# A change to a kernel

A Trainium2 kernel in raw Bass. Each change is traced through the code before it is run; then its result is given, and at the end why.

## The inputs

The reference program's inputs, by name, type and shape:

~~~text
x: float32 [1250, 768]
src: int32 [21250]
dst: int32 [21250]
edge_weight1: float32 [21250, 1]
L0_gnn_W_ah: float32 [768, 768]
L0_gnn_b_ah: float32 [768]
L0_gnn_W0: float32 [768, 768]
L0_gnn_a_src0: float32 [4, 192]
L0_gnn_a_dst0: float32 [4, 192]
L0_gnn_b0: float32 [768]
L0_gnn_W1: float32 [768, 768]
L0_gnn_a_src1: float32 [4, 192]
L0_gnn_a_dst1: float32 [4, 192]
L0_gnn_b1: float32 [768]
L0_gnn_W2: float32 [768, 768]
L0_gnn_a_src2: float32 [4, 192]
L0_gnn_a_dst2: float32 [4, 192]
L0_gnn_b2: float32 [768]
L0_gnn_W_out: float32 [2304, 768]
L0_gnn_b_out: float32 [768]
L0_mix_w_qkv: float32 [2304, 768]
L0_mix_w_proj: float32 [768, 768]
L0_mix_b_proj: float32 [768]
L0_mix_proj_mat: float32 [256, 64]
L0_ffn_switch_w: float32 [768, 8]
L0_ffn_switch_b: float32 [8]
L0_ffn_w1: float32 [8, 768, 384]
L0_ffn_b1: float32 [8, 384]
L0_ffn_w2: float32 [8, 384, 768]
L0_ffn_b2: float32 [8, 768]
~~~

## The kernel

This version passes the check below. Parts that the changes do not touch are left out, as marked.

~~~python
import itertools
from contextlib import ExitStack
import concourse.bass as bass
from concourse import mybir
ALU = mybir.AluOpType
ACT = mybir.ActivationFunctionType
AX = mybir.AxisListType
F32 = mybir.dt.float32
BF16 = mybir.dt.bfloat16
I32 = mybir.dt.int32
U32 = mybir.dt.uint32
U16 = mybir.dt.uint16
N, D, E = 1250, 768, 21250
P = 128
NT = -(-N // P)
KD = D // 128
LAYERS, GH, GC = 3, 4, 192
LH = LAYERS * GH
# ... lines 19 to 21 left out
HEADS, HD, FEATS = 12, 64, 256
# ... lines 23 to 27 left out
RATIO = FEATS ** -0.5
# ... lines 29 to 33 left out
EP = 125
CHUNKS = E // EP
TABLES = 2
# ... lines 37 to 42 left out
TURN = 32
WIDE = D + 8
BIG = 3e38
# ... lines 46 to 52 stand in the diff
ITEMS = 2 * SPLITS
HROWS = D // 2
# ... lines 55 to 62 left out
def rows(t):
    return min(P, N - t * P)
def at(t):
    return slice(t * P, t * P + rows(t))
# ... lines 67 to 72 stand in the diff
    for i in range(n + max(lag for lag, _ in stages)):
        for lag, stage in stages:
            if 0 <= i - lag < n:
                yield from stage(i - lag)
        for _ in range(ticks):
            yield None
def paced(*tracks):
    live = [[iter(steps), rate, 0.0] for steps, rate in tracks]
    while live:
        for track in list(live):
            track[2] += track[1]
            while track[2] >= 1:
                track[2] -= 1
                for step in track[0]:
                    if step is None:
                        break
                    yield step
                else:
                    live.remove(track)
# ... lines 92 to 104 stand in the diff
                yield "a_in", l + 1
            if 0 <= t - 2 < KD and l + 1 < LAYERS:
                yield "w_part", KD * (l + 1) + t - 2
            if l + 1 == LAYERS:
                if 0 <= t - 1 < KD:
                    yield "w_load", 24 + t - 1
                if 0 <= t - 2 < KD:
                    yield "w_split", 24 + t - 2
            yield "h", NT * l + t
            yield None
    yield "as_rows", 0
    yield None
def key_steps():
    for i in range(GROUPS):
        if i == 0:
            yield "keys_turn", 0
        if i + 1 < GROUPS:
            yield "keys_turn", i + 1
        yield "same", i
# ... lines 124 to 150 stand in the diff
        for half in range(2):
            yield "v", 2 * t + half
            yield None
        if t >= NT - 2:
            yield "w_load", 30 + t - NT + 2
# ... lines 156 to 209 left out
def attention_steps(done):
    def edge_z(i):
# ... lines 212 to 216 left out
    def of_half(name):
        def stage(i):
# ... lines 219 to 232 left out
def mix_steps(done):
# ... lines 234 to 240 left out
    def of(*names):
        def stage(n):
# ... lines 243 to 247 left out
    def of_two(name):
        def stage(n):
# ... lines 250 to 275 left out
def row_block(block):
    def whole(*names):
        def stage(i):
# ... lines 279 to 358 left out
class Waits:
    def __init__(self, engine, signals):
        self.engine, self.signals, self.passed = engine, signals, {}
    def wait_ge(self, name, value):
        if self.passed.get(name, 0) < value:
# ... lines 364 to 370 stand in the diff
tab_in0 tab_in1 counted count_copied count_turned absent_in ab_in0 ab_in1 edge_max shift_v shift_turned
shift_out node_bias node_out0 node_out1 mix_bias_in x_biased b1_in bo_in switch_in w1_in0
w1_in1 w1_in2 w1_in3 w1_in4 w2_in0 w2_in1 w2_in2 w2_in3 w2_in4 b2_in0 b2_in1 b2_in2 mixed_in0 mixed_in1 x2 x2_norm
x2_root xf_ready f_hi route_v route_exp rank_turned rank_rows ranks beat slotted rows_out map_mm mapped own own_out base_in0 base_in1 base_in2 base_in3 ended slots_in0 slots_in1
slots_in2 slots_in3 slots_turned slots_hi slots_lo gelu out2_mm expert_row expert_out0 expert_out1 expert_out2
expert_out3 iotas iota_f keys_turned ident_half k_in0
# ... lines 377 to 383 stand in the diff
    "row_in1": ("w_in1", 224), "x_again0": ("a_in1", 32), "x_again1": ("w_in2", 224), "mixed_out0": ("h_out0", 160),
    "mixed_out1": ("h_out1", 160),
    "dash_mm": ("x1_mm", 18), "out_mm": ("h_mm", 60), "row_turned": ("turned", 20), "row_mm": ("v_mm", 20),
    "gather_mm": ("qk_mm", 36), "acc_done": ("norm_mm", 36), "feat_used": ("top_mm", 60),
    "f_turned": ("count_turned", 20), "logit_mm": ("as_turned", 10), "hid_mm": ("asd_in", 30),
    "mix_exp": ("x1_relu", 18), "edge_exp": ("h_hi", 30), "acc_copied": ("qk_hi", 36), "att_scaled": ("x1_hi", 18),
    "out_hi": ("w_hi", 42), "row_hi": ("turned_hi", 20), "context_in": ("count_copied", 10), "edge_w": ("x1_lo", 18),
    "q_max": ("turned_lo", 20), "q_feat": ("qk_lo", 36), "out_lo": ("w_lo", 42),
    "row_lo": ("xn_ready", 10), "node_inv": ("wa_sum", 36), "att_inv": ("k_max", 60), "row_sum": ("h_set", 6),
}
def program(nc, x, src_rows, dst_rows, src_cols, dst_cols, W_ah, b_ah, Wg, a_src, a_dst, bg, W_out, b_out,
            wT_qkv, wT_proj, b_proj, projT, switch_w, switch_b, w1, b1_cols, w2, b2, out):
    ctx = ExitStack()
    with ctx:
        T, V, A, G = nc.tensor, nc.vector, nc.scalar, nc.gpsimd
        sem = {name: ctx.enter_context(nc.semaphore(name)) for name in SIGNALS}
        sem.update({name: sem[first] for name, (first, _) in TAKEN_OVER.items()})
# ... lines 401 to 403 left out
        tables = [dram(f"table{i}", (N * N + EP, 1), U16) for i in range(TABLES)]
# ... lines 405 to 415 left out
        cursor = [base]
        def size(shape, dt):
            n = {F32: 4, BF16: 2, I32: 4, U32: 4, U16: 2}[dt]
            for s in shape[1:]:
                n *= s
            return -(-n // 32) * 32
        def put(name, shape, dt=F32):
            t = nc.alloc_sbuf_tensor_at(name, shape, dt, offset=cursor[0])
            cursor[0] += size(shape, dt)
            return t
        r_zero = cursor[0] + 512
        ident, zero, ones, halves = put("ident", [128, 128]), put("zero", [128, D]), put("ones", [128, 128]), put("halves", [128, 2])
        asd = put("asd", [P, NT, 8 * LAYERS])
        r_spent = cursor[0]
        as_low = put("as_low", [P, NT, LH])
        diag, k_shift = put("diag", [P, 2, NT, HEADS]), put("k_shift", [P, NT, HEADS])
        feats = [put(f"feats_{p}", [128, 2 * FEATS], BF16) for p in ("hi", "lo")]
        m_col, eps = put("m_col", [P, LH, NT]), put("eps", [P, 1])
# ... lines 434 to 437 left out
        cursor[0] = over
# ... lines 439 to 443 left out
        place, amount16 = put("place", [EP, CHUNKS], U32), put("amount16", [EP, CHUNKS], U16)
        spare_i, spare = put("spare_i", [EP, 1], I32), put("spare", [EP, 1])
        assert cursor[0] <= after_count
        cursor[0] = over
# ... lines 448 to 461 left out
        assert cursor[0] <= after_count
# ... lines 463 to 469 stand in the diff
        assert cursor[0] <= r_b
        cursor[0] = r_a
# ... lines 472 to 474 left out
        cursor[0] = r_a
# ... lines 476 to 479 left out
        cursor[0] = r_a
# ... lines 481 to 483 left out
        cursor[0] = r_b
# ... lines 485 to 487 left out
        cursor[0] = r_b
        base_row = [put(f"base_row{i}", [P, D]) for i in range(4)]
        cursor[0] = r_b
        xnT = [put(f"xnT_{p}", [128, KD, N], BF16) for p in ("hi", "lo")]
        assert cursor[0] <= r_c
        cursor[0] = r_b
# ... lines 494 to 498 left out
        cursor[0] = r_b
# ... lines 500 to 503 left out
        cursor[0] = r_c
        wg = [[put(f"wg{i}_{p}", [128, KD, WIDE], BF16) for p in ("hi", "lo")] for i in range(2)]
        r_d = cursor[0]
        cursor[0] = r_c
# ... lines 508 to 512 left out
        cursor[0] = r_c
# ... lines 514 to 516 left out
        cursor[0] = r_c
# ... lines 518 to 522 left out
        cursor[0] = r_c
# ... lines 524 to 526 left out
        cursor[0] = r_c
# ... lines 528 to 530 left out
        cursor[0] = r_d
        stage = [put(f"stage{i}", [128, WIDE]) for i in range(3)]
        r5 = cursor[0]
        xn = [put(f"xn{i}", [P, D]) for i in range(2)]
# ... lines 535 to 538 left out
        stats = put("stats1", [P, NT, 16])
        after = cursor[0]
        cursor[0] = r5
# ... lines 542 to 547 left out
        r_e = max(after, cursor[0])
        cursor[0] = r_d
        sT_low = put("sT_low", [128, KD // 2, SLOTS])
        after_features = cursor[0]
        cursor[0] = r_d
        w_o.insert(0, [put(f"w_o0_{p}", [128, KD, D], BF16) for p in ("hi", "lo")])
        assert cursor[0] <= after_features
        cursor[0] = r_d
# ... lines 556 to 561 left out
        cursor[0] = r_d
# ... lines 563 to 566 left out
        cursor[0] = r_d
# ... lines 568 to 573 left out
        cursor[0] = after_features
        hb1 = put("hb1", [P, NT, HW])
        rb1 = [put(f"shift_b1{j}", [P, N]) for j in range(2)]
        assert cursor[0] <= r_e
        cursor[0] = r_e
# ... lines 579 to 584 stand in the diff
        cursor[0] = after_features
        w1s.append(put("w1_1", [128, KD, F]))
        w2s.append(put("w2_1", [128, KF, D]))
# ... lines 588 to 591 left out
        cursor[0] = r_f
        att = [put("att0", [P, NT, 128]), att1]
        cursor[0] = r_f
        st2 = [put(f"st2_{i}", [128, D]) for i in range(2)]
        shift = put("shift", [P, NT, TURN])
        shift_t = put("shift_t", [P, NT, TURN])
        mz, ms = put("mz", [P, NT, GH]), put("ms", [P, NT, GH])
        r_g = cursor[0]
        ab = [put(f"ab{i}", [P, N]) for i in range(2)]
# ... lines 601 to 606 stand in the diff
        orow = [put(f"orow{i}", [128, D]) for i in range(2)]
        assert cursor[0] <= r_g
        cursor[0] = r_turned
        orow += [put(f"orow{i}", [128, D]) for i in (2, 3)]
        cursor[0] = r_g
        bo = put("bo", [P, D])
        cursor[0] = r_g
# ... lines 614 to 616 left out
        cursor[0] = r_spent
        hT = [put(f"hT{i}", [128, KF, CAP]) for i in range(2)]
        assert cursor[0] <= over
        cursor[0] = r_zero
# ... lines 621 to 623 left out
        def ident_of(t):
            return ident[0:rows(t), 0:rows(t)]
# ... lines 626 to 631 stand in the diff
            if j < 24:
                l, k = divmod(j - 6, KD)
                return Wg[l][k * 128:(k + 1) * 128, :]
            if j < 30:
                k = j - 24
                return wT_qkv[k * 128:(k + 1) * 128, 2 * D:3 * D]
            n = j - 30
            c = (1 - n % 2) * D + (n // 2) * 128
            return wT_qkv[:, c:c + 128].rearrange("(k p) c -> p k c", p=128)
# ... lines 641 to 647 stand in the diff
            if j < 30:
                return buf[:, 0:D], [w[:, j - 24, :] for w in wv]
            return buf[:, 0:D].rearrange("p (k c) -> p k c", k=KD), [w[:, :, :] for w in wq[(j - 30) % 2]]
# ... lines 651 to 681 left out
        def tensor_program(engine):
# ... lines 683 to 687 left out
            def keys_turn(i):
                pe.wait_ge("pool_set", 2)
                pe.wait_ge("keys", 1)
                pe.wait_ge("same_key", KEYS_TURNED * (i - 1))
# ... lines 692 to 696 left out
            def turn(t):
                R = rows(t)
                pe.wait_ge("pool_set", 2)
                pe.wait_ge("xn_ready", t + 1)
                for g in range(2):
                    i = 2 * t + g
                    pe.wait_ge("turned_lo", i - 1)
                    for k in range(3):
                        kk = 3 * g + k
                        ins = T.transpose(bank[6 + i % 2][:, k * P:k * P + R], xn[t % 2][0:R, kk * 128:(kk + 1) * 128],
# ... lines 707 to 716 stand in the diff
                    ins = three(bank[n % 4][:, 0:c1 - c0], [w[:, k, ms] for w in wg[0]],
                                [v[:, k, c0:c1] for v in xnT], k == 0, k == KD - 1)
                ins.then_inc(sem["x1_mm"], 1)
            def h(i):
                l, t = divmod(i, NT)
                R = rows(t)
                pe.wait_ge("x1_lo", NC * KD)
                for half in range(2):
                    n = 2 * i + half
                    r = NC * KD + n
                    if n < 4:
                        pe.wait_ge("x1_relu", r - 3)
# ... lines 729 to 734 left out
                    for k in range(KD):
                        pe.wait_ge("w_lo", KD * (l + 1) + k + 1)
# ... lines 737 to 758 left out
            def qk(m, part):
                n = m // NC
                c0, c1 = chunk(m)
# ... lines 762 to 771 left out
            def norms(m):
                c0, c1 = chunk(m)
# ... lines 774 to 811 left out
            def gather(i):
                lh, half, pair = item(i)
                H = i // SPLITS
# ... lines 815 to 980 left out
            mine = dict(keys_turn=keys_turn, turn=turn, x1=x1, h=h, as_rows=as_rows_, v=v, qk=qk, norms=norms, k_top=k_top, top_turn=top_turn, top_spread=top_spread,
# ... lines 982 to 984 left out
            for name, *where in ORDER:
                if name in mine:
                    mine[name](*where)
        def vector_program(engine):
            ve = Waits(engine, sem)
            V.memset(zero[:, :], 0.0).then_inc(sem["set_up"], 1)
            V.memset(ones[:, :], 1.0).then_inc(sem["set_up"], 1)
            for rest in (asd, diag, m_col, shift):
                V.memset(rest[:], 0.0)
            V.memset(eps[:, :], EPS)
            V.memset(stats[:, :, :], 1.0).then_inc(sem["set_up"], 1)
            def keys(_):
                ve.wait_ge("edge_cols_in", 32)
                V.scalar_tensor_tensor(key_c[:, :], cols[0][:, :], float(N), cols[1][:, :], ALU.mult,
# ... lines 999 to 1018 stand in the diff
                V.reciprocal(r, u).then_inc(sem["ln_stat"], 1)
                ve.wait_ge("ln_stat", n + 2)
                V.tensor_tensor(u, v, r, ALU.mult).then_inc(sem["ln_stat"], 1)
                ve.wait_ge("ln_stat", n + 3)
                V.tensor_tensor(u, u, r, ALU.mult).then_inc(sem["ln_stat"], 1)
                ve.wait_ge("ln_stat", n + 4)
# ... lines 1025 to 1036 stand in the diff
                    i = 2 * t + g
                    ks = slice(3 * g, 3 * g + 3)
                    ps = bank[6 + i % 2][:, 0:3 * P].rearrange("p (k n) -> p k n", k=3)[:, :, 0:R]
                    ve.wait_ge("turned_hi", i + 1)
# ... lines 1041 to 1050 stand in the diff
                    ve.wait_ge("h_set", i + 1)
                    V.memset(b[:, :, GC:GC + 1], 1.0).then_inc(sem["h_set"], 1)
            def w_part(p):
                l, k = divmod(p, KD)
                j = 6 + p
                buf = stage[j % 3]
                ve.wait_ge(f"w_in{j % 3}", 16 * (j // 3 + 1))
                ve.wait_ge(f"a_in{l % 2}", 32 * (l // 2 + 1))
                for s in range(2):
                    n = 2 * p + s
                    ve.wait_ge("wa_sum", n - 1)
                    for hh in range(GH):
                        hs = slice(hh * GC, (hh + 1) * GC)
                        c = D + 4 * s + hh
                        ins = V.tensor_tensor_reduce(out=wa_tmp[n % 2][:, hs], in0=buf[:, hs],
                                                     in1=a_row[l % 2][s][:, hs], scale=1.0, scalar=0.0, op0=ALU.mult,
                                                     op1=ALU.add, accum_out=buf[:, c:c + 1])
# ... lines 1068 to 1074 stand in the diff
                                ALU.subtract).then_inc(sem["x1_lo"], 1)
            def h(i):
                l, t = divmod(i, NT)
# ... lines 1078 to 1081 left out
                ve.wait_ge("h_set", 6)
# ... lines 1083 to 1085 left out
                V.tensor_copy(asd[0:R, t, 8 * l:8 * l + 8], b[0:R, HROWS:HROWS + 8]).then_inc(sem["asd_in"], 1)
            def as_rows_(_):
                for t in range(NT):
                    R = rows(t)
                    ve.wait_ge("as_turned", t + 1)
                    V.tensor_copy(as_row_sb[:, at(t)], bank[6 + t % 2][0:8 * LAYERS, 0:R]).then_inc(sem["as_row"], 1)
                ve.wait_ge("asd_in", NT * LAYERS)
                for l in range(LAYERS):
                    V.tensor_scalar(as_low[:, :, 4 * l:4 * l + 4], asd[:, :, 8 * l:8 * l + 4], SLOPE - 1.0, None,
                                    ALU.mult).then_inc(sem["as_low_in"], 1)
            def same_(i):
                ve.wait_ge("keys", 2)
                ve.wait_ge("keys_turned", i + 1)
                for c in range(KEYS_TURNED * i, min(KEYS_TURNED * (i + 1), CHUNKS)):
                    j = c % KEYS_TURNED
                    ve.wait_ge("same_key", c - 1)
                    V.scalar_tensor_tensor(same[c % 2][:, :], bank[4 + i % 2][0:EP, j * EP:(j + 1) * EP],
                                           key_c[:, c:c + 1], later[:, :], ALU.is_equal, ALU.mult,
                                           accum_out=amount[:, c:c + 1]).then_inc(sem["same_key"], 1)
            def place_(q):
                cs = slice(q * CP, min((q + 1) * CP, CHUNKS))
                ve.wait_ge("same_key", cs.stop)
                V.tensor_scalar(moved[:, cs], key_c[:, cs], spare[:, 0:1], None, ALU.subtract).then_inc(sem["keys"], 1)
                V.scalar_tensor_tensor(amount16[:, cs], amount[:, cs], LATER, amount[:, cs], ALU.is_lt, ALU.mult)
                ve.wait_ge("keys", 2 + 2 * q + 1)
                V.scalar_tensor_tensor(moved[:, cs], amount[:, cs], LATER, moved[:, cs], ALU.is_lt,
                                       ALU.mult).then_inc(sem["keys"], 1)
                ve.wait_ge("keys", 2 + 2 * q + 2)
                V.tensor_scalar(place[:, cs], moved[:, cs], spare[:, 0:1], None, ALU.add).then_inc(sem["placed"], 1)
# ... lines 1115 to 1124 left out
            def qk_split(m):
                c0, c1 = chunk(m)
# ... lines 1127 to 1130 left out
            def norms(m):
                n = m // NC
                which, pair = 1 - n % 2, n // 2
                c0, c1 = chunk(m)
                t0 = c0 // P
# ... lines 1136 to 1177 left out
            def edge_max(i):
# ... lines 1179 to 1183 left out
                V.tensor_tensor_reduce(out=junk[0:R, :], in0=ab[lh % 2][0:R, :], in1=absent[0:R, t, :],
                                       scale=1.0, scalar=-BIG, op0=ALU.add, op1=ALU.max,
# ... lines 1186 to 1206 left out
            def edge_z(i):
# ... lines 1208 to 1220 left out
                ins.then_inc(sem["edge_z"], 1)
# ... lines 1222 to 1228 left out
            def finish(H):
# ... lines 1230 to 1309 left out
            def new_x(t):
                R = rows(t)
                st = stats3[0:R, t, :]
# ... lines 1313 to 1391 left out
            def ranked(_):
# ... lines 1393 to 1415 left out
                for a, of_token in enumerate((idx[:, :], pm[:, 1, :])):
                    V.tensor_tensor(in_tile[:, :, a * SLOT_TILES:(a + 1) * SLOT_TILES], on_tile[:, :, :],
                                    of_token.unsqueeze(2).broadcast_to([P, NT, SLOT_TILES]),
                                    ALU.mult).then_inc(sem["slotted"], 1)
                V.tensor_tensor(pm[:, 5, :], pm[:, 4, :], pm[:, 1, :], ALU.mult).then_inc(sem["slotted"], 1)
                ve.wait_ge("slotted", 11)
                V.tensor_tensor(pm[:, 6, :], pm[:, 1, :], pm[:, 5, :], ALU.subtract).then_inc(sem["slotted"], 1)
# ... lines 1423 to 1440 left out
            def expert_out(e):
                ve.wait_ge(f"b2_in{e % 3}", 16 * (e // 3 + 1))
                for part, (r0, r1) in enumerate(PARTS):
# ... lines 1444 to 1452 left out
                    ve.wait_ge("expert_row", 2 * j + 2)
                    ve.wait_ge(f"base_in{j % 4}", 16 * (j // 4 + 1))
# ... lines 1455 to 1461 stand in the diff
                        x_bias=x_bias, row_split=row_split, row_add=row_add,
                        expert_setup=expert_setup, new_x=new_x, new_norm=new_norm, logits=logits, route=route,
                        rank=rank, ranked=ranked, mapped=mapped, own=own_, slots_turn=slots_turn,
                        expert_out=expert_out)
            for name, *where in ORDER:
                if name in mine:
                    mine[name](*where)
        def scalar_program(engine):
            se = Waits(engine, sem)
# ... lines 1471 to 1480 stand in the diff
                    i = 2 * t + g
                    se.wait_ge("turned", i + 1)
                    A.activation(xnT[0][:, 3 * g:3 * g + 3, at(t)],
                                 bank[6 + i % 2][:, 0:3 * P].rearrange("p (k n) -> p k n", k=3)[:, :, 0:R],
                                 ACT.Copy).then_inc(sem["turned_hi"], 1)
            def w_split(j):
                buf, parts = w_views(j)
                se.wait_ge(f"w_in{j % 3}", 16 * (j // 3 + 1))
                if 24 <= j < 30:
                    se.wait_ge("h_mm", 2 * NT * (LAYERS - 1))
                if j >= 32:
                    se.wait_ge("qk_mm", NC * (j - 31))
                if j == 30:
                    se.wait_ge("feats_hi", 1)
                A.activation(parts[0], buf, ACT.Copy).then_inc(sem["w_hi"], 1)
            def w_part(p):
                l = p // KD
                buf, parts = w_views(6 + p)
                if l == 1:
                    se.wait_ge("x1_mm", NC * KD)
                if l == 2:
                    se.wait_ge("h_mm", 2 * NT)
# ... lines 1503 to 1509 stand in the diff
                se.wait_ge("x1_mm", n + 1)
                se.wait_ge("x1_lo", n - 1)
                A.activation(f, bank[n % 4][:, 0:c1 - c0], ACT.Relu, bias=b_col[:, m:m + 1]).then_inc(sem["x1_relu"], 1)
                se.wait_ge("x1_relu", n + 1)
                A.activation(x1T[0][:, m, c0:c1], f, ACT.Copy).then_inc(sem["x1_hi"], 1)
            def h(i):
                l, t = divmod(i, NT)
                R = rows(t)
                se.wait_ge("h_set", 6)
# ... lines 1519 to 1524 left out
            def feats_in(_):
                se.wait_ge("feats_in", 32)
                A.activation(feats[0][:, :], pf[:, :], ACT.Copy).then_inc(sem["feats_hi"], 1)
# ... lines 1528 to 1537 left out
            def qk_split(m):
                n = m // NC
                c0, c1 = chunk(m)
# ... lines 1541 to 1543 left out
                A.activation(sq[m % 3][:, 0:c1 - c0], b, ACT.Square).then_inc(sem["qk_square"], 1)
# ... lines 1545 to 1577 left out
            def exps(pair, kind, t):
# ... lines 1579 to 1586 left out
                for hh in range(2):
                    bias = (k_shift[0:R, t, 2 * pair + hh:2 * pair + hh + 1] if kind == "k"
# ... lines 1589 to 1608 left out
            def context_(pair):
                se.wait_ge("feat_used", dash_of(pair, "k", NT - 1) + 1)
                se.wait_ge("out_mm", NT * pair)
                A.activation(context[:, :, :, :],
                             bank[7][:, 0:MT * 2 * (HD + 1)].rearrange("p (m h d) -> p m h d", m=MT, h=2), ACT.Copy,
                             scale=RATIO * RATIO).then_inc(sem["context_in"], 1)
# ... lines 1615 to 1642 left out
            def new_norm(t):
                se.wait_ge("x2_norm", 6 * t + 1)
                A.activation(stats3[:, t, 15:16], stats3[:, t, 13:14], ACT.Sqrt).then_inc(sem["x2_root"], 1)
# ... lines 1646 to 1653 left out
            def route(t):
                R = rows(t)
                se.wait_ge("route_v", ROUTE_STEPS * t + 3)
                A.activation(ex[0:R, t, :], ex[0:R, t, :], ACT.Exp).then_inc(sem["route_exp"], 1)
# ... lines 1658 to 1670 left out
            def hidden(e):
                se.wait_ge("b1_in", 16)
                se.wait_ge("out2_mm", 4 * (e - 1))
                for f in range(KF):
                    i = KF * e + f
# ... lines 1676 to 1682 stand in the diff
                        slots_turn=slots_turn, hidden=hidden)
            for name, *where in ORDER:
                if name in mine:
                    mine[name](*where)
        def gpsimd_program(engine):
            ge = Waits(engine, sem)
            G.memset(ident[:, :], 0.0).then_inc(sem["pool_set"], 1)
            ge.wait_ge("pool_set", 1)
            G.affine_select(out=ident[:, :], in_=ident[:, :], compare_op=ALU.not_equal, fill=1.0, base=0,
                            pattern=[[-1, 128]], channel_multiplier=1).then_inc(sem["pool_set"], 1)
            G.memset(later[:, :], 1.0).then_inc(sem["pool_set"], 1)
            ge.wait_ge("pool_set", 3)
            G.affine_select(out=later[:, :], in_=later[:, :], compare_op=ALU.is_ge, fill=LATER, base=0,
# ... lines 1696 to 1710 stand in the diff
                                pattern=[[0, 1]], channel_multiplier=-1).then_inc(sem["pool_set"], 1)
# ... lines 1712 to 1717 stand in the diff
                for c in range(q * CP, min((q + 1) * CP, CHUNKS)):
                    i = c % TABLES
                    ge.wait_ge(f"scatter{i}", 16 * (c // TABLES))
                    G.indirect_dma_start(tables[i], bass.IndirectOffsetOnAxis(place[:, c:c + 1], axis=0),
                                         amount16[:, c:c + 1], None, compute_op=ALU.add).then_inc(sem[f"scatter{i}"], 16)
            def finish(H):
                lh, half = divmod(H, 2)
                nb = node[half]
                ge.wait_ge(f"bg_in{lh % 2}", 16 * (lh // 2 + 1))
                ge.wait_ge("node_inv", 2 * H + 2)
# ... lines 1728 to 1733 left out
                ge.wait_ge("node_scaled", H + 1)
# ... lines 1735 to 1739 left out
            def expert_setup(_):
                ge.wait_ge("node_out0", 16 * LH)
                ge.wait_ge("node_out1", 32 * LH)
                G.iota(iota8i[:, :], pattern=[[1, EXPERTS]], base=0, channel_multiplier=0).then_inc(sem["iotas"], 1)
                G.iota(idx_i[:, :], pattern=[[P, NT]], base=0, channel_multiplier=1).then_inc(sem["iotas"], 1)
                G.iota(iota_i[:, :], pattern=[[1, WIDEST]], base=0, channel_multiplier=0).then_inc(sem["iotas"], 1)
                G.memset(earlier[:, :], 1.0).then_inc(sem["pool_set"], 1)
                ge.wait_ge("pool_set", 9)
                G.affine_select(out=earlier[:, :], in_=earlier[:, :], compare_op=ALU.is_gt, fill=0.0, base=0,
                                pattern=[[-1, P]], channel_multiplier=1).then_inc(sem["pool_set"], 1)
            def slots_in(j):
                n = slots_of(j)[2]
                ge.wait_ge("rows_out", 32 * NT)
                ge.wait_ge("mapped", 1)
                ge.wait_ge("slots_turned", 2 * (j - 3))
# ... lines 1755 to 1757 left out
            def base_in(j):
                n = slots_of(j)[2]
                ge.wait_ge("own_out", 16 * NT)
                ge.wait_ge("ended", j - 3)
# ... lines 1762 to 1764 left out
            def expert_out(e):
                for j in range(2 * e, 2 * e + 2):
                    n = slots_of(j)[2]
                    ge.wait_ge("mapped", 2)
                    ge.wait_ge("ended", j + 1)
# ... lines 1770 to 1776 stand in the diff
                    mine[name](*where)
        def sync_program(engine):
            sy = Waits(engine, sem)
            S = nc.sync
# ... lines 1781 to 1792 stand in the diff
                    if ahead < KD * LAYERS:
                        w_load(6 + ahead)
            def a_in(l):
                sy.wait_ge("wa_sum", 2 * KD * (l - 1))
                for s, d in enumerate((a_src, a_dst)):
                    S.dma_start(a_row[l % 2][s][:, :],
                                d[l].rearrange("h c -> (h c)").partition_broadcast(128)).then_inc(sem[f"a_in{l % 2}"], 16)
            def h(i):
# ... lines 1801 to 1803 left out
                S.dma_start(h_rows[l, at(t), :, :], h_out[i % 3][0:rows(t), :, :]).then_inc(sem[f"h_out{i % 3}"], 16)
# ... lines 1805 to 1819 left out
            def qk_store(n):
                sy.wait_ge("qk_lo", NC * (n + 1))
                S.dma_start(qk_rows[1 - n % 2, n // 2], qk_out[n % 2][:, :, :]).then_inc(sem[f"qk_out{n % 2}"], 16)
            def count_(t):
                R = rows(t)
                sy.wait_ge("h_mm", 2 * NT * LAYERS)
                sy.wait_ge("scatter0", 16 * (CHUNKS - CHUNKS // TABLES))
                sy.wait_ge("scatter1", 16 * (CHUNKS // TABLES))
# ... lines 1828 to 1850 left out
            def head_in(lh):
# ... lines 1852 to 1863 left out
                full, rest = by_tiles(h_rows[l, :, hh, :], 0, NT)
                S.dma_start(hb[lh % 2][:, 0:FULL, :], full).then_inc(sem[f"h_in{lh % 2}"], 16)
                S.dma_start(hb[lh % 2][0:LAST, FULL, :], rest).then_inc(sem[f"h_in{lh % 2}"], 16)
            def finish(H):
                lh, half = divmod(H, 2)
                sy.wait_ge("node_bias", H + 1)
                full, rest = by_tiles(node_rows[:, lh * GC:(lh + 1) * GC], HALF * half, HALF * (half + 1))
# ... lines 1871 to 1874 left out
            def pair_in(pair):
# ... lines 1876 to 1887 left out
                full, rest = by_tiles(v_rows[pair], 0, NT)
# ... lines 1889 to 1894 left out
            def divide(pair, b):
                if b == SPLITS - 1:
                    sy.wait_ge("att_scaled", SPLITS * (pair + 1))
                    full, rest = by_tiles(attn_rows[:, pair * 128:(pair + 1) * 128], 0, NT)
# ... lines 1899 to 1925 left out
            def x_in2(u):
# ... lines 1927 to 1976 left out
            mine = dict(edges_in=edges_in, x_in=x_in, w_load=w_load, w_part=w_part, a_in=a_in, h=h, as_rows=as_rows_,
# ... lines 1978 to 2028 left out
~~~

## The check

Each version is built for the chip and then run in the instruction-level simulator with its race detector on. The run must end, and the outputs must be finite and agree with the reference within bounds. A version can fail by a data race, a semaphore race, a deadlock, NaN or inf, wrong values, a read of memory that it has not written, or a refusal by the build. The simulator fills memory that was never written with NaN and refuses most reads of bytes that still belong to an earlier tile. The race detector takes semaphore waits and drains, with what follows from them, as order. Queue order serves between TensorE's matmuls and transposes, except in the row-tile case below; on another engine it does not order a compute instruction's write after an earlier compute instruction's read, whatever the distance. It also counts as data races, when nothing orders them, two engines on one PSUM bank and 32-partition quadrant, reads included; two matmuls from different row tiles of one tiling mode into one bank and quadrant; and two Pool instructions in which different Q7 cores both read or both write the same 16 partitions, the cores being counted from each operand's start partition. A wait on an engine's compute instruction covers its earlier compute instructions. Most reads of SBUF or PSUM bytes last written under another tensor's name are refused, padding included.

## Change 1, to the kernel above

~~~diff
--- before.py
+++ after.py
@@ -46,7 +46,8 @@
 LATER = 1024.0
 COLS = [(c, min(c + 4 * P, N)) for c in range(0, N, 4 * P)]
 NC = len(COLS)
-BATCH = NT // 2
+BATCHES = ((0, 2), (2, 5), (5, 8), (8, 10))
+NEAR = 4
 HALF = NT // 2
 HN = HALF * P
 SPLITS = NT // 2
@@ -67,6 +68,10 @@
 def alike(t0, t1):
     full = [t for t in range(t0, t1) if rows(t) == P]
     return ([(t0, t0 + len(full), P)] if full else []) + [(t, t + 1, rows(t)) for t in range(t0 + len(full), t1)]
+def norm_count(b):
+    return sum(2 * (t1 - t0) + 7 for t0, t1 in BATCHES[:b])
+def batch_of(t):
+    return next(b for b, (t0, t1) in enumerate(BATCHES) if t0 <= t < t1)
 def halves_of(d):
     return [(h, slice(h * d // 2, (h + 1) * d // 2)) for h in range(2)]
 def in_step(stages, n, ticks=1):
@@ -92,13 +97,13 @@
                     break
         yield None
 def first_nodes():
-    for m in range(KD):
-        if m == 0:
+    for n in range(KD * NC):
+        if n == 0:
             yield "a_in", 0
-        yield "w_part", m
-        for c in range(NC):
-            yield "x1", NC * m + c
-            yield None
+        yield "x1", n
+        if n % NC == NC - 1:
+            yield "w_part", n // NC
+        yield None
     for l in range(LAYERS):
         for t in range(NT):
             if t == 0 and l + 1 < LAYERS:
@@ -124,27 +129,32 @@
         if i % 2 or i == GROUPS - 1:
             yield "place", i // 2
         yield None
-def first_order():
-    yield "x_in", 0
-    for j in range(3):
-        yield "w_load", j
-    yield "edges_in", 0
-    yield "ln_stats", 0
+def first_tiles():
+    yield from (("ln_tile", 0), ("ln_tile", 1), ("ln_root", 0), ("ln_tile", 2))
+    stats = {0: (("ln_tile", 3), ("ln_tile", 4), ("ln_root", 1)), 1: (("ln_tile", 5),), 2: (("ln_tile", 6),),
+             3: (("ln_tile", 7), ("ln_root", 2)), 4: (("ln_tile", 8),), 5: (("ln_tile", 9), ("ln_root", 3))}
     for t in range(NT + 1):
         if t < NT:
             yield "norm", t
-        if t == 0:
-            yield "ln_stats", 1
         if t:
             yield "turn", t - 1
-        if 2 <= t < 5:
-            yield "w_split", t - 2
-            yield "w_load", t + 1
-    for j in range(3, KD):
-        yield "w_split", j
+        for j in {0: (0, 1), 1: (2, 3), 2: (4, 5)}.get(t, ()):
+            yield "w_split", j
+        yield from stats.get(t, ())
+        yield None
     yield "keys", 0
     yield "h_set", 0
-    yield from paced((first_nodes(), 1), (key_steps(), 1))
+def first_order():
+    yield "x_in", 0
+    yield "w_first", 0
+    yield "edges_in", 0
+    tiles = first_tiles()
+    for _ in range(NEAR + 1):
+        for step in tiles:
+            if step is None:
+                break
+            yield step
+    yield from paced((first_nodes(), 1), (itertools.chain(tiles, key_steps()), 1))
 def projection_steps(done):
     yield "feats_in", 0
     for t in range(NT):
@@ -364,7 +374,7 @@
             self.engine.wait_ge(self.signals[name], TAKEN_OVER[name][1] + value if name in TAKEN_OVER else value)
             self.passed[name] = value
 SIGNALS = """
-set_up pool_set keys edge_cols_in bias_col_in x_in0 x_in1 table_zero same_key placed scatter0 scatter1 ln_stat ln_root
+set_up pool_set keys edge_cols_in bias_col_in x_in0 x_in1 x_in2 x_in3 table_zero same_key placed scatter0 scatter1 ln_stat ln_root
 xn_ready turned turned_hi turned_lo w_in0 w_in1 w_in2 w_hi w_lo a_in0 a_in1 wa_sum x1_mm x1_relu x1_hi x1_lo h_set
 h_mm h_hi asd_in h_out0 h_out1 h_out2 as_turned as_row as_rows_out as_low_in feats_zero feats_in feats_hi feats_lo
 v_set v_mm v_copy v_out0 v_out1 qk_mm qk_square qk_hi qk_lo norm_mm diag_in qk_out0 qk_out1 top_mm k_max top_v top_pe
@@ -377,7 +387,7 @@
 k_in1 h_in0 h_in1 k_feat edge_z node_scaled
 """.split()
 TAKEN_OVER = {
-    "shift_in0": ("x_in0", 80), "shift_in1": ("x_in1", 80),
+    "shift_in0": ("x_in0", 32), "shift_in1": ("x_in1", 48),
     "bg_in0": ("a_in0", 64), "bg_in1": ("bias_col_in", 16), "v_in0": ("edge_cols_in", 32),
     "v_in1": ("feats_in", 32), "q_in0": ("v_out0", 80), "q_in1": ("v_out1", 80), "att_out0": ("qk_out0", 96),
     "att_out1": ("qk_out1", 96), "out_in0": ("tab_in0", 160), "out_in1": ("tab_in1", 160), "row_in0": ("w_in0", 224),
@@ -463,7 +473,8 @@
         cursor[0] = at_logits
         iota_i = put("iota_i", [P, WIDEST], I32)
         r_a = cursor[0] = after_count
-        xs = put("xs", [P, NT, D])
+        xs = [put("xs0", [P, NEAR, D])]
+        cursor[0] = r_a + size([P, NT, D], F32)
         r_b = cursor[0]
         cursor[0] = r_a
         x1T = [put(f"x1T_{p}", [128, KD, N], BF16) for p in ("hi", "lo")]
@@ -579,6 +590,9 @@
         h_out = [put(f"h_row{i}", [P, GH, HW]) for i in range(3)]
         r_f = cursor[0]
         cursor[0] = r_e
+        w_first = [put(f"w_first{i}", [128, D]) for i in range(3)]
+        assert cursor[0] <= r_f
+        cursor[0] = r_e
         hb = [put("hb0", [P, NT, HW]), hb1]
         bgh = [put(f"bgh{i}", [P, GC]) for i in range(2)]
         assert cursor[0] <= r_f
@@ -601,6 +615,9 @@
         rb = [[put(f"shift_b0{j}", [P, N]) for j in range(2)], rb1]
         after = cursor[0]
         assert cursor[0] <= 229368
+        cursor[0] = r_f
+        xs.append(put("xs1", [P, NT - NEAR, D]))
+        r_bias = cursor[0]
         cursor[0] = r_f
         as_row_sb = put("as_row", [8 * LAYERS, N])
         cursor[0] = r_f
@@ -626,6 +643,8 @@
         def by_tiles(d, t0, t1):
             t1 = min(t1, FULL)
             return d[t0 * P:t1 * P, :].rearrange("(t p) c -> p t c", p=P), d[FULL * P:N, :]
+        def x_tile(t):
+            return xs[0][:, t, :] if t < NEAR else xs[1][:, t - NEAR, :]
         def w_from(j):
             if j < 6:
                 return W_ah[j * 128:(j + 1) * 128, :]
@@ -641,7 +660,7 @@
         def w_views(j):
             buf = stage[j % 3]
             if j < 6:
-                return buf[:, 0:D], [w[:, j, 0:D] for w in wg[0]]
+                return (buf if j < 3 else w_first[j - 3])[:, 0:D], [w[:, j, 0:D] for w in wg[0]]
             if j < 24:
                 l, k = divmod(j - 6, KD)
                 return buf[:, :], [w[:, k, :] for w in wg[(l + 1) % 2]]
@@ -707,10 +726,10 @@
                                           ident_of(t))
                     ins.then_inc(sem["turned"], 1)
             def x1(n):
-                m, c = divmod(n, NC)
+                c, m = divmod(n, KD)
                 c0, c1 = COLS[c]
                 ms = slice(m * 128, (m + 1) * 128)
-                pe.wait_ge("turned_lo", 2 * NT)
+                pe.wait_ge("turned_lo", 2 * -(-c1 // P))
                 pe.wait_ge("x1_relu", n - 3)
                 for k in range(KD):
                     pe.wait_ge("w_lo", k + 1)
@@ -999,20 +1018,21 @@
                                        ALU.add).then_inc(sem["keys"], 1)
                 ve.wait_ge("pool_set", 5)
                 V.tensor_copy(spare[:, :], spare_i[:, :]).then_inc(sem["keys"], 1)
-            def ln_stats(b):
+            def ln_tile(t):
+                R = rows(t)
+                b = batch_of(t)
+                st = stats[0:R, t, :]
+                n = norm_count(b) + 2 * (t - BATCHES[b][0])
                 ve.wait_ge("set_up", 3)
-                ve.wait_ge(f"x_in{b}", 16 * BATCH)
-                for t in range(b * BATCH, (b + 1) * BATCH):
-                    R = rows(t)
-                    st = stats[0:R, t, :]
-                    V.bn_stats(st[:, 0:6], xs[0:R, t, 0:D // 2])
-                    V.bn_stats(st[:, 6:12], xs[0:R, t, D // 2:D]).then_inc(sem["ln_stat"], 1)
-                    n = 16 * b + 2 * (t - b * BATCH)
-                    ve.wait_ge("ln_stat", n + 1)
-                    V.bn_aggr(st[:, 12:14], st[:, 0:12]).then_inc(sem["ln_stat"], 1)
-                bs = slice(b * BATCH, (b + 1) * BATCH)
-                v, r, u = stats[:, bs, 13], stats[:, bs, 14], stats[:, bs, 15]
-                n = 16 * b + 2 * BATCH
+                ve.wait_ge(f"x_in{b}", 16 * (BATCHES[b][1] - BATCHES[b][0]))
+                V.bn_stats(st[:, 0:6], x_tile(t)[0:R, 0:D // 2])
+                V.bn_stats(st[:, 6:12], x_tile(t)[0:R, D // 2:D]).then_inc(sem["ln_stat"], 1)
+                ve.wait_ge("ln_stat", n + 1)
+                V.bn_aggr(st[:, 12:14], st[:, 0:12]).then_inc(sem["ln_stat"], 1)
+            def ln_root(b):
+                bs = slice(*BATCHES[b])
+                mean, v, r, u = (stats[:, bs, i] for i in (12, 13, 14, 15))
+                n = norm_count(b) + 2 * (bs.stop - bs.start)
                 ve.wait_ge("ln_stat", n)
                 V.tensor_scalar(v, v, LN_EPS, None, ALU.add).then_inc(sem["ln_stat"], 1)
                 ve.wait_ge("ln_root", b + 1)
@@ -1025,12 +1045,8 @@
                 V.tensor_scalar(u, u, -0.5, 1.5, ALU.mult, ALU.add).then_inc(sem["ln_stat"], 1)
                 ve.wait_ge("ln_stat", n + 5)
                 V.tensor_tensor(r, r, u, ALU.mult).then_inc(sem["ln_stat"], 1)
-            def norm(t):
-                R = rows(t)
-                ve.wait_ge("ln_stat", 16 * (t // BATCH + 1))
-                ve.wait_ge("turned", 2 * (t - 1))
-                V.tensor_scalar(xn[t % 2][0:R, :], xs[0:R, t, :], stats[0:R, t, 12:13], stats[0:R, t, 14:15],
-                                ALU.subtract, ALU.mult).then_inc(sem["xn_ready"], 1)
+                ve.wait_ge("ln_stat", n + 6)
+                V.scalar_tensor_tensor(mean, mean, -1.0, r, ALU.mult, ALU.mult).then_inc(sem["ln_stat"], 1)
             def turn(t):
                 R = rows(t)
                 for g in range(2):
@@ -1041,10 +1057,14 @@
                     V.tensor_tensor(xnT[1][:, ks, at(t)], ps, xnT[0][:, ks, at(t)],
                                     ALU.subtract).then_inc(sem["turned_lo"], 1)
             def w_split(j):
+                if j < KD:
+                    return
                 buf, parts = w_views(j)
+                ve.wait_ge("w_lo", KD)
                 ve.wait_ge("w_hi", j + 1)
                 V.tensor_tensor(parts[1], buf, parts[0], ALU.subtract).then_inc(sem["w_lo"], 1)
             def h_set(_):
+                ve.wait_ge("w_lo", KD)
                 for b in h_out:
                     V.memset(b[:, :, :], 0.0).then_inc(sem["h_set"], 1)
                 for i, b in enumerate(h_out):
@@ -1068,7 +1088,7 @@
                     ins.then_inc(sem["wa_sum"], 1)
                 w_split(j)
             def x1(n):
-                m, c = divmod(n, NC)
+                c, m = divmod(n, KD)
                 c0, c1 = COLS[c]
                 ve.wait_ge("x1_hi", n + 1)
                 V.tensor_tensor(x1T[1][:, m, c0:c1], x1f[n % 2][:, 0:c1 - c0], x1T[0][:, m, c0:c1],
@@ -1455,7 +1475,7 @@
                     ve.wait_ge("mapped", 3)
                     V.scalar_tensor_tensor(orow[o][0:n, :], orow[o][0:n, :], gate[0:n, j:j + 1], base_row[j % 4][0:n, :],
                                            ALU.mult, ALU.add).then_inc(sem["ended"], 1)
-            mine = dict(edge_z=edge_z, keys=keys, ln_stats=ln_stats, norm=norm, turn=turn, w_split=w_split, h_set=h_set,
+            mine = dict(edge_z=edge_z, keys=keys, ln_tile=ln_tile, ln_root=ln_root, turn=turn, w_split=w_split, h_set=h_set,
                         w_part=w_part, x1=x1, h=h, as_rows=as_rows_, same=same_, place=place_, feats_in=feats_in, qk_split=qk_split, norms=norms,
                         k_top=k_top, top_max=top_max, top_turn=top_turn, top_spread=top_spread, count=count_, absent=absent_, edge_max=edge_max, shifts=shifts, weigh=weigh,
                         finish=finish, q_exp=q_exp, divide=divide, out_split=out_split,
@@ -1471,10 +1491,19 @@
             def keys(_):
                 se.wait_ge("pool_set", 2)
                 A.activation(ident16[:, :], ident[:, :], ACT.Copy).then_inc(sem["ident_half"], 1)
-            def ln_stats(b):
-                bs = slice(b * BATCH, (b + 1) * BATCH)
-                se.wait_ge("ln_stat", 16 * b + 2 * BATCH + 1)
+            def w_first_(_):
+                for j in range(KD):
+                    A.dma_start(w_views(j)[0], w_from(j)).then_inc(sem[f"w_in{j % 3}"], 16)
+            def ln_root(b):
+                bs = slice(*BATCHES[b])
+                se.wait_ge("ln_stat", norm_count(b) + 2 * (bs.stop - bs.start) + 1)
                 A.activation(stats[:, bs, 15], stats[:, bs, 13], ACT.Sqrt).then_inc(sem["ln_root"], 1)
+            def norm(t):
+                R = rows(t)
+                se.wait_ge("ln_stat", norm_count(batch_of(t) + 1))
+                se.wait_ge("turned", 2 * (t - 1))
+                A.activation(xn[t % 2][0:R, :], x_tile(t)[0:R, :], ACT.Identity, bias=stats[0:R, t, 12:13],
+                             scale=stats[0:R, t, 14:15]).then_inc(sem["xn_ready"], 1)
             def turn(t):
                 R = rows(t)
                 for g in range(2):
@@ -1503,7 +1532,7 @@
                 se.wait_ge("wa_sum", 2 * p + 2)
                 A.activation(parts[0], buf, ACT.Copy).then_inc(sem["w_hi"], 1)
             def x1(n):
-                m, c = divmod(n, NC)
+                c, m = divmod(n, KD)
                 c0, c1 = COLS[c]
                 f = x1f[n % 2][:, 0:c1 - c0]
                 se.wait_ge("bias_col_in", 16)
@@ -1676,7 +1705,8 @@
                     se.wait_ge("hid_mm", i + 1)
                     A.activation(hT[e % 2][:, f, :], bank[i % 2][:, 0:CAP], ACT.Gelu,
                                  bias=b1c[:, e, f:f + 1]).then_inc(sem["gelu"], 1)
-            mine = dict(keys=keys, ln_stats=ln_stats, turn=turn, w_split=w_split, w_part=w_part, x1=x1, h=h,
+            mine = dict(keys=keys, w_first=w_first_, ln_root=ln_root, norm=norm, turn=turn, w_split=w_split,
+                        w_part=w_part, x1=x1, h=h,
                         feats_in=feats_in, v=v, qk_split=qk_split, count=count_, edge_exp=edge_exp, evict=evict, k_exp=k_exp,
                         q_exp=q_exp, q_feat=q_feat, context=context_, divide=divide, out_split=out_split,
                         row_split=row_split, new_norm=new_norm, f_turn=f_turn, route=route, rank_turn=rank_turn,
@@ -1696,15 +1726,6 @@
                             pattern=[[1, EP]], channel_multiplier=-1).then_inc(sem["pool_set"], 1)
             G.iota(spare_i[:, :], pattern=[[0, 1]], base=N * N, channel_multiplier=1).then_inc(sem["pool_set"], 1)
             def edges_in(_):
-                ge.wait_ge("set_up", 1)
-                for b in range(2):
-                    ge.wait_ge(f"x_in{b}", 16 * BATCH)
-                none = zero[:, :].bitcast(U16)
-                for table in tables:
-                    G.dma_start(table[0:N * N, :].rearrange("(p t n) o -> p t (n o)", p=EP, n=N),
-                                none[0:EP, 0:N].unsqueeze(1).broadcast_to([EP, N // EP, N])
-                                ).then_inc(sem["table_zero"], 16)
-                    G.dma_start(table[N * N:, :], none[0:EP, 0:1]).then_inc(sem["table_zero"], 16)
                 G.memset(halves[:, :], 1.0).then_inc(sem["pool_set"], 1)
                 ge.wait_ge("pool_set", 6)
                 G.affine_select(out=halves[:, 0:1], in_=halves[:, 0:1], compare_op=ALU.is_ge, fill=0.0, base=63,
@@ -1712,6 +1733,11 @@
                 ge.wait_ge("pool_set", 7)
                 G.affine_select(out=halves[:, 1:2], in_=halves[:, 1:2], compare_op=ALU.is_ge, fill=0.0, base=-64,
                                 pattern=[[0, 1]], channel_multiplier=1).then_inc(sem["pool_set"], 1)
+            def w_split(j):
+                if j < KD:
+                    buf, parts = w_views(j)
+                    ge.wait_ge("w_hi", j + 1)
+                    G.tensor_tensor(parts[1], buf, parts[0], ALU.subtract).then_inc(sem["w_lo"], 1)
             def place_(q):
                 ge.wait_ge("table_zero", 32 * TABLES)
                 ge.wait_ge("placed", q + 1)
@@ -1770,7 +1796,7 @@
                     G.indirect_dma_start(out, bass.IndirectOffsetOnAxis(to_row[0:n, j:j + 1], axis=0),
                                          orow[j % OUT_ROWS][0:n, :], None, bounds_check=N - 1, oob_is_err=False
                                          ).then_inc(sem[f"expert_out{j % OUT_ROWS}"], 16)
-            mine = dict(edges_in=edges_in, place=place_, finish=finish,
+            mine = dict(edges_in=edges_in, w_split=w_split, place=place_, finish=finish,
                         expert_setup=expert_setup, slots_in=slots_in, base_in=base_in, expert_out=expert_out)
             for name, *where in ORDER:
                 if name in mine:
@@ -1781,12 +1807,21 @@
             def edges_in(_):
                 for i, d in enumerate((src_cols, dst_cols)):
                     S.dma_start(cols[i][:, :], d).then_inc(sem["edge_cols_in"], 16)
+                sy.wait_ge("set_up", 1)
+                for b, (t0, t1) in enumerate(BATCHES):
+                    sy.wait_ge(f"x_in{b}", 16 * (t1 - t0))
+                none = zero[:, :].bitcast(U16)
+                for table in tables:
+                    S.dma_start(table[0:N * N, :].rearrange("(p t n) o -> p t (n o)", p=EP, n=N),
+                                none[0:EP, 0:N].unsqueeze(1).broadcast_to([EP, N // EP, N])
+                                ).then_inc(sem["table_zero"], 16)
+                    S.dma_start(table[N * N:, :], none[0:EP, 0:1]).then_inc(sem["table_zero"], 16)
             def x_in(_):
                 for t in range(NT):
-                    S.dma_start(xs[0:rows(t), t, :], x[at(t), :]).then_inc(sem[f"x_in{t // BATCH}"], 16)
+                    S.dma_start(x_tile(t)[0:rows(t), :], x[at(t), :]).then_inc(sem[f"x_in{batch_of(t)}"], 16)
                 S.dma_start(b_col[:, :], b_ah).then_inc(sem["bias_col_in"], 16)
             def w_load(j):
-                sy.wait_ge("w_lo", j - 2)
+                sy.wait_ge("w_lo", j - 5 if j < 9 else j - 2)
                 S.dma_start(w_views(j)[0] if j >= 24 else stage[j % 3][:, 0:D], w_from(j)).then_inc(sem[f"w_in{j % 3}"], 16)
             def w_part(p):
                 for ahead in (range(3) if p == 0 else (p + 2,)):
~~~

### Trace

1. The diff in order.
 - Constants and helpers: BATCH becomes BATCHES (0,2),(2,5),(5,8),(8,10) and NEAR = 4; `norm_count` and `batch_of` are new.
 - `first_nodes`, `first_tiles`, `first_order`: x1 runs column chunk by chunk, and tiles interleave with it after five tile steps.
 - SIGNALS gains x_in2 and x_in3; the shift_in bases become 32 and 48.
 - SBUF: xs splits into xs0 at r_a and xs1 at r_f; w_first, three buffers, sits at r_e.
 - `w_views`: j = 3..5 map to w_first.
 - PE x1: the chunk order and the turned_lo wait change.
 - Vector: ln_tile and ln_root replace ln_stats, norm leaves, w_split skips j < 6, h_set gains a wait.
 - Scalar: `w_first_` issues six DMAs; ln_root and norm are new.
 - Pool: table zeroing leaves, and w_split writes the low parts of j < 6.
 - Sync: table zeroing arrives, x_in is split by batch, and the w_load wait changes.

2. Does ln_stat count right? Batch 0 has base 0. Tile 0 waits for 1 after its second bn_stats, and its bn_aggr makes 2; tile 1 ends at 4. ln_root(0) has n = 4: eps 5, reciprocal 6, two products 7 and 8, scalar 9, product 10, mean 11. norm_count(1) = 2·2+7 = 11. Batch 1 starts at 11, adds 6+7 and ends at 24; the last batch has base 37 and ends at 48. The Vector order is tiles 0, 1, root 0, 2, 3, 4, root 1, 5, 6, 7, root 2, 8, 9, root 3, which matches. The counts agree.

3. Is the normalisation the same? The mean column becomes mean·(−1)·r, and Identity computes scale·x + bias = r·x − mean·r. The Trainium skill's "ScalarE: Activation LUTs" page gives out = func(scale·in + bias), with scale and bias allowed as per-partition operands. The values agree. For the last tile only 98 rows are used; the other stats rows were set to 1.0.

4. Can norm overwrite xn too early? norm(2) waits turned ≥ 2, the two turns of tile 0. norm(9) waits 16, through tile 7. Scalar's list has turn t−2 before norm t, so no cycle forms. The x_in waits reach Scalar through ln_stat.

5. x1T lies on r_a over xs0, 4·768·4 = 12288 bytes. Does x1T[0] at n = 0 overwrite live x? PE x1(0) waits turned_lo ≥ 2·4 = 8, so tile 3 is turned, so norm(3) has finished, and x1_mm carries that to Scalar. Tiles 4 to 9 are in xs1 at r_f. No overlap is met there. xs1 takes 18432 bytes; from r_f the later buffers st2, shift, shift_t, mz, ms and ab already take 9024 + 10048 = 19072, under the asserted end.

6. PE order: x1(0) comes after turns 0..3, then turn 4, x1(1), and so on. x1(6), chunk 1, wants turned_lo 16, tile 7, which is turned before x1(4). x1(12) wants 20 and every turn precedes it. The banks are n%4 for x1, 6/7 for turns and, by `same_`, 4/5 for keys, so they are disjoint. The placement of x1f is in lines left out and is not guessed at.

7. Pool w_split: the operands are SBUF, fp32 and bf16 in, bf16 out, full 128 partitions, and it waits w_hi ≥ j+1. w_lo reaches 6 from Pool; Vector adds 7 onward only after `ve.wait_ge("w_lo", KD)`. The two writers of this semaphore are ordered. h_set waits for w_lo 6 before it clears h_out over w_first.

8. Table zeroing on sync: it waits set_up and x_in 32, 48, 48, 32, all issued earlier on the same queue by x_in. table_zero still totals 64 for two tables. The takeover bases 32 and 48 equal the x_in0 and x_in1 totals. SIGNALS comes to 146 names, below the 256 on the core, of which some are reserved.

9. `w_first_` on Scalar: `for j in range(KD): A.dma_start(w_views(j)[0], w_from(j)).then_inc(sem[f"w_in{j % 3}"], 16)`. By hand:
 - j = 0: stage[0], w_in0 += 16.
 - j = 1: stage[1], w_in1.
 - j = 2: stage[2], w_in2.
 - j = 3: w_first[0], w_in0 += 16.
 - j = 4: w_first[1], w_in1.
 - j = 5: w_first[2], w_in2.
 Nothing waits between them. The destinations are distinct, but each semaphore has two DMAs in flight.

10. What do the waiters ask? Scalar w_split(0) has `se.wait_ge(f"w_in{j % 3}", 16 * (j // 3 + 1))`, that is w_in0 ≥ 16, and then reads stage[0]. Does 16 mean DMA 0 landed? The old w_load(3) waited w_lo ≥ 1, so DMA 3 could not start before split 0 had consumed DMA 0. That wait has gone for j < 6. The Trainium skill's "DMA: Bandwidth & Descriptors" page says completion is not FIFO per issuing engine, and that when two DMAs in flight share a semaphore, a wait for the first multiple can pass on the second's early increments. So w_in0 ≥ 16 can be met by a mixture of both DMAs' increments, with stage[0] partly unwritten. The same holds for w_in1 at j = 1 and w_in2 at j = 2.

11. Does another wait separate them? Before w_split(0), Scalar waits only on ln_stat, for the root and norm(0); nothing there depends on w_in. Issue order on Scalar's queue does not make completion FIFO. Later, w_load(6) waits w_lo ≥ 1, which does not show that DMA 3 landed, so on the same reasoning w_in0 ≥ 32 for split 3 is not fully guarded either. The DMAs that share an x_in semaphore or edge_cols_in are waited on at their full total.

12. Weighing: the norm arithmetic, x1T over xs0, the ordering and the counts close. The open fault is the w_in0..2 waits for 16 with two unordered increments outstanding. It exists on every schedule as an ambiguity, at the first weight split, ahead of any stale value it could cause. The unprinted placement of x1f is a lesser risk. The forecast is a semaphore race, with a plain data race on stage[0] the nearest alternative.

Verdict before the run: it fails with a semaphore race (chance of passing: 17 in 100).

### Result

The version failed with a data race.

~~~text
RaceCondition: Single-core race (core 0)
WRITE(xs1_249) without proper synchronization with prior op WRITE(shift_241) which is DVE instruction #6, but this WRITE is only synchronized with DVE instructions through #0. The current op is SDMA packets on HWDGE queue of SP (qSPDynamicHW) engines 0,1,2,3,4,5,6,7,8,9,10,11,12,13,14,15 (#6 on engine 0).
Prior Instruction I-9152 : DVE Memset out=[dt.float32@shift_241_set:[[320, 128], [1, 320]]] mode=Const constant=0 
Current Instruction I-16589 :  SP DMACopy out=[dt.float32@xs1_249_set+1536:[[4608, 128], [1, 768]]] in=[dt.float32@in_x_set+589824:[[768, 128], [1, 768]]] queue=qSPDynamicHW mode=Copy oob_is_err=True cce_op=AluOpType.bypass single_packet=False ant_dge_precooked=True  update:S[x_in2]+=16
~~~

## Trying a fix

The message names the DMA of x tile 6: `xs1` element 1536 is 2·768, semaphore `x_in2`. It writes over the `shift` memset without waiting. `xs.append(put("xs1", ...))` starts at `r_f`; `shift` starts 6144 bytes above it, after two 3072-byte `st2` rows, exactly where tile 6 starts. A wait before the DMA would still let x destroy the zeros, so the memset here must follow the readers of x tile 6: waiting for all ten norms covers them, with `ln_stat` covering the Vector reads. `h_set` is late enough, and its increments publish the memset. Step 10's separate slip also stands: DMA 3 can meet `w_in0` ≥ 16, and `j - 5` lets DMA 6 meet split 3's 32. Each later load must follow the counted increments or their wait.

~~~diff
--- before.py
+++ after.py
@@ -1009,5 +1009,5 @@
             V.memset(zero[:, :], 0.0).then_inc(sem["set_up"], 1)
             V.memset(ones[:, :], 1.0).then_inc(sem["set_up"], 1)
-            for rest in (asd, diag, m_col, shift):
+            for rest in (asd, diag, m_col):
                 V.memset(rest[:], 0.0)
             V.memset(eps[:, :], EPS)
@@ -1066,4 +1066,6 @@
             def h_set(_):
                 ve.wait_ge("w_lo", KD)
+                ve.wait_ge("xn_ready", NT)
+                V.memset(shift[:], 0.0)
                 for b in h_out:
                     V.memset(b[:, :, :], 0.0).then_inc(sem["h_set"], 1)
@@ -1494,4 +1496,5 @@
             def w_first_(_):
                 for j in range(KD):
+                    se.wait_ge(f"w_in{j % 3}", 16 * (j // 3))
                     A.dma_start(w_views(j)[0], w_from(j)).then_inc(sem[f"w_in{j % 3}"], 16)
             def ln_root(b):
@@ -1822,5 +1825,5 @@
                 S.dma_start(b_col[:, :], b_ah).then_inc(sem["bias_col_in"], 16)
             def w_load(j):
-                sy.wait_ge("w_lo", j - 5 if j < 9 else j - 2)
+                sy.wait_ge("w_lo", j - 2)
                 S.dma_start(w_views(j)[0] if j >= 24 else stage[j % 3][:, 0:D], w_from(j)).then_inc(sem[f"w_in{j % 3}"], 16)
             def w_part(p):
~~~

The zeros now land after `xn_ready` reaches 10 and before the six `h_set` increments that Vector's `h` awaits. Loads 3 to 5 follow loads 0 to 2, and loads 6 to 8 follow splits 3 to 5, so each `w_in` wait has one meaning. No total changes, and the awaited steps stand earlier in every list, so no cycle appears. The main risk is another early tenant of the `xs1` or `w_first` bytes in lines left out. Chance of passing: 77 in 100.

The patched version passed the check.

The run confirms that the patched version builds, ends and agrees with the reference; it was not run on a chip. The patch cures the overwrite and loses none of the split of `xs`. The `xn_ready` wait repeats order that `turned_hi` already gives. The `w_in` hunks, which no run tested alone, give up having loads 0 to 5 all in flight and the earlier start of loads 6 to 8. For loads 0 to 5, splits 0 to 2 could instead wait for 32.

## Why change 1 failed

The rule is the check's own: two writes of the same bytes on different queues, as here, need a wait or a drain, or what follows from them, to order them. Sync runs `x_in` first in ORDER and it waits for nothing. Before the change all of `xs` lay at `r_a`, below `r_b`, away from `shift`.

The settled rule for the `w_in` counts is that an increment outside a wait's count must be ordered after that wait or after the increments it counts.

A chip could be harmed (not run): by the Trainium skill's architecture page the engines run in parallel and synchronise only through semaphores, so a DMA landing first loses 320 columns of tile 6 to zeros.

The trace in hindsight. Step 5 went wrong. It listed "st2, shift, shift_t, mz, ms and ab" as the buffers at `r_f`, but used them only for a space total, after writing "No overlap is met there". It never asked when each of them is first written. The printed loop `for rest in (asd, diag, m_col, shift)` writes one of them at the start of Vector's program.

The counts in steps 2, 5, 6 and 8 hold on recount, among them `ln_stat` 48 (step 2), 19072 bytes (step 5) and 146 names (step 8).

Steps 9 to 11 name a second fault that no run reported; its effect was not run. By the Trainium skill's DMA page, two DMAs in flight on one semaphore make a wait for 16 ambiguous. The patched version does not have it: each of loads 3 to 5 waits for the load before it on its semaphore, and loads 6 to 8 wait for splits 3 to 5. Step 12's ranking put this fault ahead of a write pair never looked for.

To carry over. When a buffer moves onto an address that other tensors share, check every read and write of those tensors, the set-up memsets at the start included, for a wait or a drain, or what follows from them, that orders it before the new buffer's first write or after its last use, and every write for whether its data must outlive that buffer, and do not stop at the space total.
